# Scan input product kept in a two-bank PSUM tile; expert up-projection on two alternating banks, with the activation engine's unit order rearranged

A Trainium2 kernel in raw Bass, reviewed for correctness before it was run.

## The reference

~~~python
import numpy as np
import jax
import jax.numpy as jnp
def _softmax(x, axis=-1):
    return jax.nn.softmax(x, axis=axis)
def _gelu(x):
    return jax.nn.gelu(x, approximate=True)
def _silu(x):
    return jax.nn.silu(x)
def _sigmoid(x):
    return jax.nn.sigmoid(x)
def _layernorm(x, axis=-1, eps=1e-05):
    m = jnp.mean(x, axis=axis, keepdims=True)
    v = jnp.var(x, axis=axis, keepdims=True)
    return (x - m) / jnp.sqrt(v + eps)
def _scatter_add(tgt, idx, src, axis=0):
    return tgt.at[idx].add(src)
def _segment_sum(src, seg, n):
    return jax.ops.segment_sum(src, seg, n)
kernel_name = 'mk_prb_d1_jaxref_r4_8826d1'
def setup_inputs(seed: int=0):
    np.random.seed(seed)
    _w = jnp.asarray
    def _L0_attn_setup():
        import jax, jax.numpy as jnp
        import numpy as np
        DT_RANK = 64
        D_STATE = 16
        DIM_INNER = 256
        IN_FEATURES = 256
        def _combine(c1, c2):
            a1, b1 = c1
            a2, b2 = c2
            return (a1 * a2, a2 * b1 + b2)
        key = jax.random.key(seed)
        ks = jax.random.split(key, 4)
        B, L = (4, 512)
        x = jax.random.normal(ks[0], (B, L, IN_FEATURES), dtype=jnp.float32)
        W_deltaBC = jax.random.normal(ks[1], (DT_RANK + 2 * D_STATE, IN_FEATURES), dtype=jnp.float32) / np.sqrt(IN_FEATURES)
        W_dt = jax.random.normal(ks[2], (DIM_INNER, DT_RANK), dtype=jnp.float32) / np.sqrt(DT_RANK)
        b_dt = jax.random.normal(ks[3], (DIM_INNER,), dtype=jnp.float32) * 0.01
        A_log = jnp.log(jnp.tile(jnp.arange(1, D_STATE + 1, dtype=jnp.float32), (DIM_INNER, 1)))
        D_param = jnp.ones((DIM_INNER,), dtype=jnp.float32)
        return {'x': x, 'W_deltaBC': W_deltaBC, 'W_dt': W_dt, 'b_dt': b_dt, 'A_log': A_log, 'D_param': D_param}
    _L0_attn_in = _L0_attn_setup()
    def _L0_ffn_setup():
        import jax, jax.numpy as jnp
        import numpy as np
        B, S, H, E, K, F = (4, 512, 256, 8, 128, 1024)
        key = jax.random.key(seed)
        k0, k1, k2, k3 = jax.random.split(key, 4)
        sc = lambda d: 1.0 / np.sqrt(d).astype(np.float32)
        return {'x': jax.random.normal(k0, (B, S, H), jnp.float32), 'Wg': jax.random.normal(k1, (E, H), jnp.float32) * sc(H), 'W1': jax.random.normal(k2, (E, H, F), jnp.float32) * sc(H), 'b1': jnp.zeros((E, F), jnp.float32), 'W2': jax.random.normal(k3, (E, F, H), jnp.float32) * sc(F), 'b2': jnp.zeros((E, H), jnp.float32)}
    _L0_ffn_in = _L0_ffn_setup()
    _d = {'L0_attn_x': _L0_attn_in['x'], 'L0_attn_W_deltaBC': _L0_attn_in['W_deltaBC'], 'L0_attn_W_dt': _L0_attn_in['W_dt'], 'L0_attn_b_dt': _L0_attn_in['b_dt'], 'L0_attn_A_log': _L0_attn_in['A_log'], 'L0_attn_D_param': _L0_attn_in['D_param'], 'L0_ffn_Wg': _L0_ffn_in['Wg'], 'L0_ffn_W1': _L0_ffn_in['W1'], 'L0_ffn_b1': _L0_ffn_in['b1'], 'L0_ffn_W2': _L0_ffn_in['W2'], 'L0_ffn_b2': _L0_ffn_in['b2']}
    _x0 = _d['L0_attn_x']
    _d['L0_attn_x'] = jax.random.normal(jax.random.fold_in(jax.random.key(seed), 1), (32, 512, 256), dtype=_x0.dtype)
    del _x0
    return _d
def reference(L0_attn_x, L0_attn_W_deltaBC, L0_attn_W_dt, L0_attn_b_dt, L0_attn_A_log, L0_attn_D_param, L0_ffn_Wg, L0_ffn_W1, L0_ffn_b1, L0_ffn_W2, L0_ffn_b2):
    def _L0_attn_ref(x, W_deltaBC, W_dt, b_dt, A_log, D_param):
        import jax, jax.numpy as jnp
        import numpy as np
        DT_RANK = 64
        D_STATE = 16
        DIM_INNER = 256
        IN_FEATURES = 256
        def _combine(c1, c2):
            a1, b1 = c1
            a2, b2 = c2
            return (a1 * a2, a2 * b1 + b2)
        deltaBC = x @ W_deltaBC.T
        delta, Bmat, Cmat = jnp.split(deltaBC, [DT_RANK, DT_RANK + D_STATE], axis=-1)
        delta = jax.nn.softplus(delta @ W_dt.T + b_dt)
        A = -jnp.exp(A_log)
        D = D_param
        deltaA = jnp.exp(delta[..., None] * A)
        BX = delta[..., None] * Bmat[:, :, None, :] * x[..., None]
        _, hs = jax.lax.associative_scan(_combine, (deltaA, BX), axis=1)
        y = jnp.einsum('blds,bls->bld', hs, Cmat) + D * x
        return y
    def _L0_ffn_ref(x, Wg, W1, b1, W2, b2):
        import jax, jax.numpy as jnp
        import numpy as np
        B, S, H, E, K, F = (4, 512, 256, 8, 128, 1024)
        b, s, h = x.shape
        logits = jnp.einsum('bsh,eh->bse', x, Wg)
        Sm = jnp.swapaxes(jax.nn.softmax(logits, axis=-1), 1, 2)
        G, I = jax.lax.top_k(Sm, K)
        ex = jnp.take_along_axis(x[:, None, :, :], I[..., None], axis=2)
        h1 = jax.nn.gelu(jnp.einsum('bekh,ehf->bekf', ex, W1) + b1[None, :, None, :])
        out = jnp.einsum('bekf,efh->bekh', h1, W2) + b2[None, :, None, :]
        out = G[..., None] * out
        new_x = jnp.zeros_like(x).at[jnp.arange(b)[:, None, None], I].add(out)
        return new_x
    x = L0_attn_x
    xn = _layernorm(x, axis=-1)
    x = x + _L0_attn_ref(xn, L0_attn_W_deltaBC, L0_attn_W_dt, L0_attn_b_dt, L0_attn_A_log, L0_attn_D_param) + _L0_ffn_ref(xn, L0_ffn_Wg, L0_ffn_W1, L0_ffn_b1, L0_ffn_W2, L0_ffn_b2)
    return x
_drawn_inputs = setup_inputs
def setup_inputs(seed=0):
    import zlib
    import numpy as np
    out = dict(_drawn_inputs(seed))
    spreads = {'L0_attn_D_param': (1.0, 0.2), 'L0_ffn_b1': (0.0, 0.8), 'L0_ffn_b2': (0.0, 0.764)}
    factors = {'L0_attn_b_dt': 8.0}
    for name, (base, spread) in spreads.items():
        noise = np.random.default_rng([zlib.crc32(name.encode()), seed]).standard_normal(out[name].shape)
        drawn = base * np.exp(spread * noise) if base else spread * noise
        out[name] = jnp.asarray(drawn.astype(out[name].dtype))
    for name, factor in factors.items():
        out[name] = (out[name] * factor).astype(out[name].dtype)
    return out
~~~

## The kernel before

This version passed the check below.

Parts that the change does not touch are left out, as marked.

~~~python
import numpy as np
import concourse.bass as bass
from concourse import mybir
from contextlib import ExitStack
F32 = mybir.dt.float32
BF16 = mybir.dt.bfloat16
F32R = mybir.dt.float32r
U32 = mybir.dt.uint32
I32 = mybir.dt.int32
ALU = mybir.AluOpType
ACT = mybir.ActivationFunctionType
AX = mybir.AxisListType
P = 128
NB, T, D = 32, 512, 256
R, N = 64, 16
E, K, F = 8, 128, 1024
TC, HC, FC = T // P, D // P, F // P
BC = R + 2 * N
HALF = NB // 2
UB = 2
UT = UB * K
SLOTS = 4
STEPS = N // SLOTS
BODY = 4
BU = BODY * SLOTS
NJ = NB // BODY
NU = NB * SLOTS
LATE = 6
W1_PARTS = 4
EPS = 1e-5
GATE = 4
ROWS = 2 * GATE
EARLY = tuple(range(HALF + ROWS + 2, NB + 3)) + (NB + 4, NB + 6)
LEAD = len(EARLY)
# ... lines 35 to 39 left out
def build(nc, x, wdbc, wdt, bdt, alog, dpar, wg, w1, b1, w2, b2, out):
    ctx = ExitStack()
    with ctx:
        def sb(name, shape, dt=F32):
            return ctx.enter_context(nc.sbuf_tensor(name, shape, dt))
        def bank(name):
            return ctx.enter_context(nc.psum_tensor(name, [P, 512], F32))
        def sem(name):
            return ctx.enter_context(nc.semaphore(name))
        xn_rows = nc.dram_tensor("xn_rows", [NB * T, D], F32, kind="Internal").ap()
        xn_cols = nc.dram_tensor("xn_cols", [NB, P, HC, T], F32, kind="Internal").ap()
# ... lines 51 to 107 left out
        def small(*shape):
            n = int(np.prod(shape))
            at[0] += n
            t = hflat[:, at[0] - n:at[0]]
            return t.rearrange("p (a b) -> p a b", a=shape[0]) if len(shape) == 2 else t.rearrange(
                "p (a b c) -> p a b c", a=shape[0], b=shape[1])
        probs = small(TC, NB, E)
# ... lines 115 to 118 left out
        wg_wide = small(HC * GATE, GATE * E)
        lgt = small(1, T)[0:GATE * E, 0]
        work = prod[:, 0, :, :]
        vals, idx_f = small(2, K), small(2, K)
        idx_u = small(2, K).bitcast(U32)
        row_i = sb("row_i", [P, 2], I32)
        row_f = sb("row_f", [P, 2])
        b2_f = prod[0:E, 1, 0, 0:D]
        b2_hi, b2_mid, b2_lo = (prod[0:E, 1, 1, i * D // 2:(i + 1) * D // 2].bitcast(BF16) for i in range(3))
        bank_b, bank_c = bank("bank_b"), bank("bank_c")
        bank_o = bank("bank_o")
        bank_t = bank("bank_t")
        bank_l = [bank(f"bank_l{i}") for i in range(4)]
        params_in = sem("params_in")
        b1_in = sem("b1_in")
        ident_made = sem("ident_made")
        pick_made = sem("pick_made")
        row_made = sem("row_made")
        consts_set = sem("consts_set")
        zero_set = sem("zero_set")
        wide_set = sem("wide_set")
        a_exp = sem("a_exp")
        a_made = sem("a_made")
        wdt_split = sem("wdt_split")
        b2_step = sem("b2_step")
# ... lines 144 to 223 left out
        def _(sp):
            def held(sem, value):
                wait(sp, sem, value)
                if not isinstance(value, int):
                    sp.sem_inc(turn["sp"], 1)
            def load_w1(e, hc, ge):
                held(w1_lo_done, ge * W1_PARTS + hc * (W1_PARTS // 2))
                sp.dma_start(w1_raw[:], w1_tiles[e][:, hc]).then_inc(w1_in, 16)
            def load_w2(e, par, free):
                held(down_done, free)
                sp.dma_start(w2_sb[:, par], w2_tiles[e]).then_inc(w2_in[par], 16)
            def rows(q):
                for r in range(ROWS):
# ... lines 237 to 242 left out
                    if there(b - 4, NB):
                        held(xnt_done, b * 2 - 6)
                        sp.dma_start(xn_cols[b - 4], xtr[:, r % 2]).then_inc(cols_out[r % 2], 16)
            both(rows, NB // ROWS)(sp)
            held(b2_step, 5)
            for row, part in enumerate((b2_hi, b2_mid, b2_lo)):
                sp.dma_start(b2_all[row:row + 1, :].rearrange("p (e d) -> p e d", e=E), part).then_inc(b2_moved, 16)
            load_w1(0, 1, 0)
            load_w2(0, 0, 0)
            for r in range(2):
                held(cols_out[r], 16 * NB // 2)
            for b in range(2):
                sp.dma_start(xnt[:, b], xn_cols[b]).then_inc(xnt_in[b], 16)
            def residual(part):
                rows = slice(part * UB, part * UB + UB)
                sp.dma_start(out[rows], x[rows]).then_inc(resid_out[part * UB // HALF], 16)
            for part in range(4):
                residual(part)
# ... lines 261 to 294 left out
        def _(pool):
            nc.gpsimd.memset(ident[:], 0.0).then_inc(ident_made, 1)
            nc.gpsimd.memset(neg_half[:], -0.5).then_inc(consts_set, 1)
            pool.wait_ge(ident_made, 1)
# ... lines 299 to 302 left out
            for part in range(3):
                pool.wait_ge(pick_made, part + 1)
                nc.gpsimd.affine_select(out=pick[:], in_=pick[:], compare_op=ALU.not_equal, fill=1.0,
                                        base=-32 * part, pattern=[[-1, 2 * N]],
                                        channel_multiplier=1).then_inc(pick_made, 1)
            def split_w1(ge, par, hc, piece):
                pool.wait_ge(w1_hi_done, ge * HC + hc + 1)
                w = F * HC // W1_PARTS
                cols = slice(piece * w, (piece + 1) * w)
# ... lines 312 to 346 left out
            def main(j):
                for k in range(BU):
# ... lines 349 to 354 left out
                    for i in range(STEPS):
                        n = sl * STEPS + i
                        s = b * N + n
                        if there(b, NB):
                            pool.wait_ge(prod_done, s + 1)
                            if n == 0:
                                pool.wait_ge(skip_done, b + 1)
# ... lines 362 to 376 left out
                        if i in (1, 2) and there(u - 2, NU):
# ... lines 378 to 380 left out
                            wait(pool, scattered, u * 32 - 64 + 16 * c)
                            wait(pool, y_added, b * 16 - (32 if sl == 0 else 16))
                            so = 2 * ((sl + 2) % SLOTS) + c
                            pool.sem_inc(turn["pool"], 1)
# ... lines 385 to 389 left out
                        if i == 3 and sl == 0 and there(b - 2, NB):
                            pool.wait_ge(yrow_done, b * 2 - 2)
                            if isinstance(u, int):
                                pool.wait_ge(scattered, 32 * min(u - 1, NU))
                            else:
                                pool.wait_ge(scattered, u * 32 - 32)
# ... lines 396 to 398 left out
        def _(act):
# ... lines 400 to 403 left out
            for half in range(2):
                act.dma_start(b1_all[:, half], b1).then_inc(b1_in, 16)
            def round_w1(ge, par, hc, used):
                act.wait_ge(w1_in, (ge * HC + hc) * 16 + 16)
                wait(act, up_done, used)
                nc.scalar.copy(w1_hi[:, par, hc], w1_raw[:]).then_inc(w1_hi_done, 1)
            def rows(q):
                for r in range(ROWS):
                    b = q * ROWS + r
                    g, gq = q * 2 + r // GATE, r // GATE % 2
                    if isinstance(q, int) and b == 5:
                        act.wait_ge(params_in, 16 * 7)
                        nc.scalar.activation(a_sb[:], a_sb[:], ACT.Exp).then_inc(a_exp, 1)
                        nc.scalar.copy(wdt_hi[:], wdt_sb[:]).then_inc(wdt_split, 1)
                    if isinstance(q, int) and b == HALF + ROWS + 1:
                        act.wait_ge(probs_tr, 1)
                        nc.scalar.copy(work[:, 0], bank_b[:]).then_inc(work_in, 1)
                    if isinstance(q, int) and b == NB:
                        round_w1(0, 0, 0, 0)
                    if there(b - 1, NB):
                        i4 = (r - 1) % 4
                        act.wait_ge(shift_done, b)
                        wait(act, rows_out[i4], (q * 2 + (r - 1) // 4) * 16)
                        wait(act, xn_tr, b - 4)
                        for c in range(TC):
                            i = nc.scalar.activation(xno[:, i4, c], xin[:, i4, c], ACT.Identity,
                                                     bias=shift[:, i4, c:c + 1], scale=rstd[:, i4, c:c + 1])
                        i.then_inc(xn_done, 1)
                    if there(b - 2, NB):
                        par = r % 2
                        act.wait_ge(xn_tr, b - 1)
                        wait(act, cols_out[par], (q * (ROWS // 2) + (r - 2) // 2) * 16)
                        wait(act, logits_done, b - 3)
                        for hc in range(HC):
                            nc.scalar.copy(xtr[:, par, hc], bank_l[2 * par + hc][:]).then_inc(xnt_done, 1)
                    if r % GATE == 1 and there(g - 2, NB // GATE):
                        act.wait_ge(lsh_done, g - 1)
                        nc.scalar.activation(lexp[:, gq], lsh[:, gq], ACT.Exp).then_inc(lexp_done, 1)
            both(rows, NB // ROWS)(act)
            def take_bc(nb):
                act.wait_ge(bc_proj, nb)
                wait(act, hi_moved, nb * 16 - 16)
                nc.scalar.copy(bc_hi[64:96, :], bank_t[64:96, :]).then_inc(hi_done, 1)
                wait(act, z_done, nb * 2 - 2)
                nc.scalar.copy(low_hi[:], bank_t[0:R, :]).then_inc(low_hi_done, 1)
            def take_yrow(half, taken, added):
                act.wait_ge(y_tr, taken)
                wait(act, y_added, added)
                nc.scalar.copy(yrow[:, 2 * half:2 * half + 2], bank_t[:].rearrange("p (c d) -> p c d", c=2)).then_inc(yrow_done, 1)
            def take_mid(nb):
                act.wait_ge(rest_done, nb)
                wait(act, mid_moved, nb * 16 - 16)
                wait(act, lo_done, nb - 1)
                nc.scalar.copy(bc_mid[64:96, :], bc_rest[64:96, :]).then_inc(mid_done, 1)
            def take_z(nb, par, dt):
                act.wait_ge(z_done, nb * 2 - 1 + dt)
                wait(act, delta_done, nb - 1)
                wait(act, du_done, nb - 2)
                wait(act, decay_done, (nb - 2) * 2 * N)
                nc.scalar.activation(zabs[:, dt], bank_t[:], ACT.Abs, bias=bdt_sb[:, dt:dt + 1]).then_inc(z_taken, 1)
                nc.scalar.activation(delta[:, par, dt], bank_t[:], ACT.Relu, bias=bdt_sb[:, dt:dt + 1]).then_inc(z_taken, 1)
            def softplus_exp(nb):
                act.wait_ge(z_taken, nb * 4)
                nc.scalar.activation(zabs[:], zabs[:], ACT.Exp, scale=-1.0).then_inc(sp_step, 1)
            def softplus_ln(nb):
                act.wait_ge(sp_step, nb * 2 - 1)
                nc.scalar.activation(zabs[:], zabs[:], ACT.Ln, bias=1.0).then_inc(sp_step, 1)
            def skip_term(par, loaded, used):
                act.wait_ge(xnt_in[par], loaded)
                wait(act, sum_done, used)
                for dt in range(HC):
                    i = nc.scalar.activation(skip[:, dt], xnt[:, par, dt], ACT.Copy, scale=dpar_sb[:, dt:dt + 1])
                i.then_inc(skip_done, 1)
            def decays(par, dpar_, sl, free, nb):
                act.wait_ge(delta_done, nb)
                wait(act, scan_done, free)
                for i in range(STEPS):
                    n = sl * STEPS + i
                    for dt in range(HC):
                        nc.scalar.activation(decay[:, par, i, dt, 1:T], delta[:, dpar_, dt, 1:T], ACT.Exp,
                                             scale=a_sb[:, dt, n:n + 1]).then_inc(decay_done, 1)
            def take_ext(k, nu, used):
                act.wait_ge(ex_tr, nu)
                wait(act, up_done, used)
                nc.scalar.copy(ext_hi[:, k % 2], bank_t[:].rearrange("p (c t) -> p c t", c=HC)).then_inc(ext_hi_done, 1)
            act.wait_ge(probs_tr, 2)
            nc.scalar.copy(work[:, 1], bank_l[1][:]).then_inc(work_in, 1)
            act.wait_ge(a_made, 1)
            for par in range(2):
                act.wait_ge(cols_out[par], 16 * NB // 2)
            act.wait_ge(logits_done, NB)
            skip_term(0, 16, 0)
            take_bc(1)
            take_mid(1)
            for dt in range(HC):
                take_z(1, 0, dt)
            softplus_exp(1)
            softplus_ln(1)
            round_w1(0, 0, 1, 0)
            act.wait_ge(zero_set, 1)
            decays(0, 0, 0, 0, 1)
# ... lines 505 to 508 left out
            def main(j):
                for k in range(BU):
                    m, sl = k // SLOTS, k % SLOTS
                    u, b = j * BU + k, j * BODY + m
                    e2 = k // 8
                    if k % 8 == 0 and there(u, NU):
                        wait(act, down_done, u - 8)
                        nc.scalar.copy(b1_st[:, e2], b1_all[:, :, :].rearrange("p a f -> p (a f)")[:, bass.ds(j * 2 * FC + e2 * FC, FC)]).then_inc(staged, 1)
                        nc.scalar.copy(b2_st[:, e2], b2_all[:, bass.ds((j * 2 + e2) % E * D, D)]).then_inc(staged, 1)
                    if sl == 0 and there(b, NB):
                        nc.scalar.copy(gate_st[:, m], gate_all[:, bass.ds(b * 8, 8)]).then_inc(gates_staged, 1)
                    if there(u - 2, NU):
                        act.wait_ge(down_done, u - 1)
                        wait(act, scattered, u * 32 - 96)
                        gm = ((k - 2) // SLOTS) % BODY
                        act.wait_ge(gates_staged, b + (1 if sl >= 2 else 0))
                        for i in range(UB):
                            col = 2 * ((sl + 2) % SLOTS) + i
                            nc.scalar.activation(og[:, k % 2, i], bank_o[:, i * D:(i + 1) * D], ACT.Copy,
                                                 scale=gate_st[:, gm, col:col + 1]).then_inc(og_done, 1)
                    if there(b, NB) and there(b + 1, NB):
                        if sl == 3:
                            skip_term((m + 1) % 2, (j * 2 + (m + 1) // 2 + 1) * 16, b * N + 1)
                        if sl == 2:
                            take_z(b + 2, (m + 1) % 2, 1)
                            softplus_exp(b + 2)
                    if sl == 3 and there(b - 1, NB):
                        take_yrow(0, b * 2 - 1, b * 16 - 16)
                    if there(u + 1, NU):
                        nd = ((k + 1) // SLOTS) % 2
                        decays((k + 1) % 2, nd, (sl + 1) % SLOTS, u * 4, b + (2 if sl == 3 else 1))
                        take_ext(k + 1, u + 2, u * 4)
                    if there(b, NB) and there(b + 1, NB):
                        if sl == 1:
                            take_mid(b + 2)
                        if sl == 2:
                            softplus_ln(b + 2)
                    if sl == 0 and there(u, NU - BU // 2):
                        round_w1(j * 2 + e2 + 1, (e2 + 1) % 2, m % 2, (u - k % 8) * 4)
                    if there(u, NU):
                        act.wait_ge(staged, j * 4 + 2 * e2 + 2)
                        wait(act, down_done, u - 1)
                        for f in range(FC):
                            if f % 2 == 0:
                                act.wait_ge(up_done, u * 4 + f // 2 + 1)
                            nc.scalar.activation(hid[:, k % 2, f], bank_l[f // 2][:, (f % 2) * UT:(f % 2 + 1) * UT],
                                                 ACT.Gelu_apprx_tanh, bias=b1_st[:, e2, f:f + 1]).then_inc(gelu_done, 1)
                    if there(b, NB) and there(b + 1, NB):
                        if sl == 0:
                            take_bc(b + 2)
                        if sl == 1:
                            take_z(b + 2, (m + 1) % 2, 0)
                    if sl == 3 and there(b - 1, NB):
                        take_yrow(1, b * 2, b * 16 - 16)
            both(main, NJ)(act)
        @block.vector
        def _(dve):
            nc.vector.memset(ones3[:], 1.0).then_inc(consts_set, 1)
            nc.vector.memset(wg_wide, 0.0).then_inc(wide_set, 1)
            dve.wait_ge(row_made, 1)
# ... lines 569 to 572 left out
            dve.wait_ge(row_made, 3)
            nc.vector.tensor_scalar(row_f[:, 1:2], row_f[:, 0:1], float(HALF * T), None, ALU.add).then_inc(row_made, 1)
            ops, last = 0, [0, 0]
            def top_round(half, t):
                nonlocal ops
                v8, i8, w = vals[:, half, 8 * t:8 * t + 8], idx_u[:, half, 8 * t:8 * t + 8], work[:, half]
                if t:
                    dve.wait_ge(round_op, last[half])
                nc.vector.max(v8, w).then_inc(round_op, 1)
                dve.wait_ge(round_op, ops + 1)
# ... lines 583 to 586 left out
            def parameters():
# ... lines 588 to 597 left out
                for hc in range(HC):
                    for place in range(GATE):
                        dve.wait_ge(wide_set, 1)
                        nc.vector.tensor_copy(wg_wide[:, hc * GATE + place, place * E:(place + 1) * E], wg_sb[:, hc]).then_inc(wide_set, 1)
            def rows(q):
                for r in range(ROWS):
# ... lines 604 to 647 left out
                    if there(b, NB):
                        dve.wait_ge(mv_done, b * TC + TC)
                        nc.vector.tensor_scalar(vare[:, i4], mv[:, i4, :, 1], EPS, None, ALU.add).then_inc(vare_done, 1)
                    if isinstance(q, int) and b == 2:
                        parameters()
# ... lines 653 to 671 left out
            def ext_low(k, nu, used):
                dve.wait_ge(ext_hi_done, nu)
                wait(dve, up_done, used)
                nc.vector.tensor_tensor(ext_lo[:, k % 2], bank_t[:].rearrange("p (c t) -> p c t", c=HC),
                                        ext_hi[:, k % 2].bitcast(F32), ALU.subtract).then_inc(ext_lo_done, 1)
            def take_delta(nb, par):
                dve.wait_ge(sp_step, nb * 2)
                nc.vector.tensor_tensor(delta[:, par], delta[:, par], zabs[:], ALU.add).then_inc(delta_done, 1)
            def take_du(nb, par, loaded):
                dve.wait_ge(delta_done, nb)
                dve.wait_ge(xnt_in[par], loaded)
                nc.vector.tensor_tensor(du[:, par], delta[:, par], xnt[:, par], ALU.mult).then_inc(du_done, 1)
            def multiply_b(s, place, par, b):
                dve.wait_ge(b_ready, s + 1)
                dve.wait_ge(du_done, b + 1)
                wait(dve, prod_done, s - 1)
                nc.vector.tensor_tensor(state[:, place], du[:, par], bank_b[:][:, None, :].broadcast_to([P, HC, T]),
                                        ALU.mult).then_inc(bx_done, 1)
            def picks_numbered(half):
                dve.wait_ge(round_op, last[half])
                nc.vector.tensor_scalar(idx_f[:, half], idx_u[:, half], row_f[:, half:half + 1], None,
                                        ALU.add).then_inc(picks, 1)
            def picks_out(half):
                dve.wait_ge(picks_tr, half + 1)
                for dst, part in ((idx_all, 0), (gate_all, 1)):
                    nc.vector.tensor_copy(dst[:, half * P:(half + 1) * P].rearrange("p (e b) -> p b e", e=E),
                                          bank_l[3 * half][:, part * P:(part + 1) * P].rearrange("p (b e) -> p b e", e=E)
                                          ).then_inc(picks_done, 1)
            dve.wait_ge(a_exp, 1)
            nc.vector.tensor_scalar(a_sb[:], a_sb[:], -1.0, None, ALU.mult).then_inc(a_made, 1)
            dve.wait_ge(wdt_split, 1)
            nc.vector.tensor_tensor(wdt_lo[:], wdt_sb[:], wdt_hi[:].bitcast(F32), ALU.subtract).then_inc(wdt_split, 1)
            dve.wait_ge(row_made, 4)
            for r in range(4):
                dve.wait_ge(rows_out[r], 16 * NB // 4)
            dve.wait_ge(xn_tr, NB)
            nc.vector.memset(decay[:, :, :, :, 0:1], 0.0).then_inc(zero_set, 1)
            between = {1: lambda: take_rest(1), 2: lambda: take_low(1), 3: lambda: take_lo(1, 0, 0), 9: lambda: take_delta(1, 0),
                       10: lambda: take_du(1, 0, 16)}
            dve.wait_ge(work_in, 2)
            for t in range(K // 8):
                if LEAD + t < K // 8:
                    top_round(0, LEAD + t)
                if LEAD + t == K // 8:
                    picks_numbered(0)
                if t in between:
                    between[t]()
                top_round(1, t)
                if LEAD + t == K // 8:
                    picks_out(0)
            picks_numbered(1)
            dve.wait_ge(b2_moved, 16 * 3)
            multiply_b(0, 0, 0, 0)
            ext_low(0, 1, 0)
            picks_out(1)
            def main(j):
                for k in range(BU):
                    m, sl = k // SLOTS, k % SLOTS
                    u, b = j * BU + k, j * BODY + m
                    if not there(b, NB):
                        continue
                    par = m % 2
                    for i in range(STEPS):
                        n = sl * STEPS + i
                        s = b * N + n
                        if sl == 1 and i == 0 and there(b + 1, NB):
                            take_rest(b + 2)
                        if sl == 1 and i == 1 and there(b + 1, NB):
                            take_low(b + 2)
                        dve.wait_ge(decay_done, s * 2 + 2)
                        dve.wait_ge(bx_done, s + 1)
                        h = state[:, i % 2].rearrange("p c t -> p (c t)")
                        nc.vector.tensor_tensor_scan(h, decay[:, k % 2, i].rearrange("p c t -> p (c t)"), h, 0.0,
                                                     ALU.mult, ALU.add).then_inc(scan_done, 1)
                        if there(s + 1, NB * N):
                            multiply_b(s + 1, (i + 1) % 2, par if n < N - 1 else 1 - par, b if n < N - 1 else b + 1)
                        dve.wait_ge(c_ready, s + 1)
                        wait(dve, sum_done, s - 3)
                        dve.wait_ge(scan_done, s + 1)
                        nc.vector.tensor_tensor(prod[:, i], state[:, i % 2], bank_c[:][:, None, :].broadcast_to([P, HC, T]),
                                                ALU.mult).then_inc(prod_done, 1)
                        if i == 2 and there(u + 1, NU):
                            ext_low(k + 1, u + 2, u * 4)
                        if sl == 1 and i == 3 and there(b + 1, NB):
                            take_lo(b + 2, (m + 1) % 2, b * N)
                        if sl == 2 and i == 3 and there(b + 1, NB):
                            take_delta(b + 2, (m + 1) % 2)
                        if sl == 3 and i == 2 and there(b + 1, NB):
                            take_du(b + 2, (m + 1) % 2, (j * 2 + (m + 1) // 2 + 1) * 16)
            both(main, NJ)(dve)
        @block.tensor
        def _(pe):
            pe.wait_ge(ident_made, 2)
            def probs_lines(half, bank_, groups):
                pe.wait_ge(probs_done, groups)
                for c in range(TC):
                    i = nc.tensor.transpose(bank_[:, c * P:(c + 1) * P],
                                            probs[:, c, half * HALF:(half + 1) * HALF, :].rearrange("p b e -> p (b e)"), ident[:])
                i.then_inc(probs_tr, 1)
            def rows(q):
                for r in range(ROWS):
                    b = q * ROWS + r
                    par = r % 2
                    if isinstance(q, int) and b == HALF + ROWS:
                        probs_lines(0, bank_b, HALF // GATE)
                    if there(b, NB):
                        pe.wait_ge(xn_done, b + 1)
                        wait(pe, xnt_done, b * 2 - 2)
                        for hc in range(HC):
                            for c in range(TC):
                                i = nc.tensor.transpose(bank_l[2 * par + hc][:, c * P:(c + 1) * P],
                                                        xno[:, r % 4, c, hc * P:(hc + 1) * P], ident[:])
                        i.then_inc(xn_tr, 1)
                    if there(b - 1, NB):
                        pp, place = (r - 1) % 2, (r - 1) % GATE
                        lg = (bank_o, bank_c)[(r - 1) // GATE % 2]
                        pe.wait_ge(xnt_done, b * 2)
                        if place == 0:
                            wait(pe, lgt_done, q * 2 + (r - 1) // GATE - 1)
                        if isinstance(q, int) and b == 1:
                            pe.wait_ge(wide_set, 1 + HC * GATE)
                        for hc in range(HC):
                            i = nc.tensor.matmul(lg[0:GATE * E, :], wg_wide[:, hc * GATE + place], xtr[:, pp, hc],
                                                 start=(place == 0 and hc == 0), stop=(place == GATE - 1 and hc == HC - 1))
                        i.then_inc(logits_done, 1)
                    g = q * 2 + r // GATE
                    if r % GATE == 1 and there(g - 1, NB // GATE):
# ... lines 799 to 801 left out
                        for c in range(TC):
                            i = nc.tensor.transpose(bank_t[:, c * GATE * E:(c + 1) * GATE * E], lgt[:, c * P:(c + 1) * P],
                                                    ident[0:GATE * E, 0:GATE * E])
                        i.then_inc(lg_tr, 1)
# ... lines 806 to 812 left out
            def expand(nb, dt):
# ... lines 814 to 817 left out
                nc.tensor.matmul(bank_t[:], wdt_hi[:, cols], low_lo[:], start=False, stop=False)
                nc.tensor.matmul(bank_t[:], wdt_lo[:, cols], low_hi[:], start=False, stop=True).then_inc(z_done, 1)
            def chosen_columns(k, count, taken):
                pe.wait_ge(gathered[k % 2], count)
# ... lines 822 to 826 left out
                o.then_inc(ex_tr, 1)
            def y_rows(par, half):
                for c in (2 * half, 2 * half + 1):
                    for dt in range(HC):
# ... lines 831 to 833 left out
            def spread_b(s, n, par):
                wait(pe, bx_done, s)
                nc.tensor.matmul(bank_b[:], pick[:, n:n + 1].broadcast_to([3 * 2 * N, P]), bcs[:, par],
                                 start=True, stop=True).then_inc(b_ready, 1)
            def stack_whole(b):
# ... lines 839 to 842 left out
            pe.wait_ge(consts_set, 2)
            probs_lines(1, bank_l[1], NB // GATE)
            project(1, 0, 16)
            pe.wait_ge(hi_done, 1)
            pe.wait_ge(rest_done, 1)
            pe.wait_ge(wdt_split, 2)
            expand(1, 0)
            pe.wait_ge(z_taken, 2)
            expand(1, 1)
            pe.wait_ge(work_in, 2)
            def picks_lines(half):
                pe.wait_ge(picks, half + 1)
                nc.tensor.transpose(bank_l[3 * half][:, 0:P], idx_f[:, half], ident[:])
                nc.tensor.transpose(bank_l[3 * half][:, P:2 * P], vals[:, half], ident[:]).then_inc(picks_tr, 1)
            picks_lines(0)
            stack_whole(0)
            spread_b(0, 0, 0)
            pe.wait_ge(z_taken, 4)
            chosen_columns(0, 32, 0)
            picks_lines(1)
            def main(j):
                for k in range(BU):
                    m, sl = k // SLOTS, k % SLOTS
                    u, b = j * BU + k, j * BODY + m
                    e2, le2 = k // 8, ((k - 1) // 8) % 2
                    for q in range(2 * STEPS):
                        s = u * STEPS + q // 2
                        n = sl * STEPS + q // 2
                        if there(b, NB):
                            if q % 2 == 0 and there(s + 1, NB * N):
                                if n == N - 1:
                                    stack_whole(b + 1)
                                spread_b(s + 1, (n + 1) % N, m % 2 if n < N - 1 else (m + 1) % 2)
                            if q % 2 == 1:
                                wait(pe, prod_done, s)
                                nc.tensor.matmul(bank_c[:], pick[:, N + n:N + n + 1].broadcast_to([3 * 2 * N, P]),
                                                 bcs[:, m % 2], start=True, stop=True).then_inc(c_ready, 1)
# ... lines 880 to 882 left out
                        if q == 0 and sl == 3 and there(b - 1, NB):
                            pe.wait_ge(sum_done, b * N)
                            y_rows((m - 1) % 2, 0)
                        if q == 3 and there(u + 1, NU):
                            if sl == 1 and there(b + 1, NB):
                                pe.wait_ge(low_lo_done, b + 2)
                                pe.wait_ge(rest_done, b + 2)
                            if sl == 2 and there(b + 1, NB):
                                pe.wait_ge(z_taken, b * 4 + 8)
                            if sl == 3 and there(b - 1, NB):
                                pe.wait_ge(yrow_done, b * 2 - 1)
                            if sl == 0 and there(b - 2, NB):
                                pe.wait_ge(yrow_done, b * 2 - 2)
                            chosen_columns(k + 1, (j * 8 + (k + 1) // 2 + 1) * 32, u + 1)
                        if q < 4 and there(u, NU):
                            if q == 0:
                                pe.wait_ge(ext_lo_done, u + 1)
                                if k % 8 == 0:
                                    pe.wait_ge(w1_lo_done, (j * 2 + e2 + 1) * W1_PARTS)
                            wait(pe, gelu_done, u * 8 - 8 + 2 * q + 2)
                            if isinstance(u, int) and u == 0 and q == 0:
                                pe.wait_ge(picks_done, 2)
                            if isinstance(u, int) and u == 0 and q == 3:
                                pe.wait_ge(picks_done, 4)
                            for f in (2 * q, 2 * q + 1):
                                for hc in range(HC):
                                    for w, m_ in ((w1_hi, ext_hi), (w1_hi, ext_lo), (w1_lo, ext_hi)):
                                        i = nc.tensor.matmul(bank_l[q][:, (f % 2) * UT:(f % 2 + 1) * UT],
                                                             w[:, e2, hc, f * P:(f + 1) * P], m_[:, k % 2, hc],
                                                             start=(hc == 0 and w is w1_hi and m_ is ext_hi),
                                                             stop=(hc == HC - 1 and w is w1_lo))
                            i.then_inc(up_done, 1)
                        if q >= 4 and there(u - 1, NU):
                            if q == 4:
                                wait(pe, og_done, u * 2 - 2)
                                pe.wait_ge(gelu_done, u * 8)
                                if k % 8 == 1:
                                    pe.wait_ge(w2_in[e2], j * 16 + 16)
                                    pe.wait_ge(staged, j * 4 + 2 * e2 + 2)
                            c = (q - 4) // 2
                            o = bank_o[:, c * D:(c + 1) * D]
                            if q % 2 == 0:
                                nc.tensor.matmul(o, ones3[:], b2_st[:, le2], start=True, stop=False)
                            for f in range(4 * (q % 2), 4 * (q % 2) + 4):
                                i = nc.tensor.matmul(o, hid[:, (k - 1) % 2, f, c * K:(c + 1) * K], w2_sb[:, le2, f],
                                                     start=False, stop=(f == FC - 1))
                            if q == 7:
                                i.then_inc(down_done, 1)
                        if q == LATE:
                            if there(u + 1, NU):
# ... lines 933 to 943 left out
_NAMES = ["x", "wdbc", "wdt", "bdt", "alog", "dpar", "wg", "w1", "b1", "w2", "b2"]
def kernel(**inputs):
# ... lines 946 to 963 left out
    for name in _NAMES:
        a = np.ascontiguousarray(laid[name])
        arrays[f"in_{name}"] = a
        args.append(nc.dram_tensor(f"in_{name}", a.shape, mybir.dt.from_np(a.dtype), kind="ExternalInput").ap())
    out = nc.dram_tensor("out_0", (NB, T, D), F32, kind="ExternalOutput").ap()
# ... lines 969 to 972 left out
~~~

## The change

The product delta·x·B moves from the SBUF `state` buffer to a PSUM tile `bank_x` spanning two banks, and the scan reads it from there and writes only `state`. To free those banks, the expert up-projection alternates between two banks instead of four, so GELU pairs 0 and 1 hand their banks back to the tensor engine within the same unit. ScalarE now runs the GELU pairs early in a unit, with `take_mid`, `round_w1` and `take_ext` between them and the decay exponentials after them. `take_delta` moves one step later on VectorE to match.

~~~diff
--- before.py
+++ after.py
@@ -127,9 +127,11 @@
         b2_hi, b2_mid, b2_lo = (prod[0:E, 1, 1, i * D // 2:(i + 1) * D // 2].bitcast(BF16) for i in range(3))
         bank_b, bank_c = bank("bank_b"), bank("bank_c")
         bank_o = bank("bank_o")
         bank_t = bank("bank_t")
-        bank_l = [bank(f"bank_l{i}") for i in range(4)]
+        bank_x = ctx.enter_context(nc.psum_tensor("bank_x", [P, HC * T], F32))
+        bank_l = [bank("bank_l0"), bank("bank_l1")]
+        tr_banks = bank_l + [bank_x[:, 0:T], bank_x[:, T:2 * T]]
         params_in = sem("params_in")
         b1_in = sem("b1_in")
         ident_made = sem("ident_made")
         pick_made = sem("pick_made")
@@ -434,9 +436,9 @@
                         act.wait_ge(xn_tr, b - 1)
                         wait(act, cols_out[par], (q * (ROWS // 2) + (r - 2) // 2) * 16)
                         wait(act, logits_done, b - 3)
                         for hc in range(HC):
-                            nc.scalar.copy(xtr[:, par, hc], bank_l[2 * par + hc][:]).then_inc(xnt_done, 1)
+                            nc.scalar.copy(xtr[:, par, hc], tr_banks[2 * par + hc][:, 0:T]).then_inc(xnt_done, 1)
                     if r % GATE == 1 and there(g - 2, NB // GATE):
                         act.wait_ge(lsh_done, g - 1)
                         nc.scalar.activation(lexp[:, gq], lsh[:, gq], ACT.Exp).then_inc(lexp_done, 1)
             both(rows, NB // ROWS)(act)
@@ -481,8 +483,16 @@
                     n = sl * STEPS + i
                     for dt in range(HC):
                         nc.scalar.activation(decay[:, par, i, dt, 1:T], delta[:, dpar_, dt, 1:T], ACT.Exp,
                                              scale=a_sb[:, dt, n:n + 1]).then_inc(decay_done, 1)
+            def gelus(u, j, k, e2, pair):
+                if pair == 0:
+                    act.wait_ge(staged, j * 4 + 2 * e2 + 2)
+                    wait(act, down_done, u - 1)
+                act.wait_ge(up_done, u * 4 + pair + 1)
+                for f in (2 * pair, 2 * pair + 1):
+                    nc.scalar.activation(hid[:, k % 2, f], bank_l[pair % 2][:, (f % 2) * UT:(f % 2 + 1) * UT],
+                                         ACT.Gelu_apprx_tanh, bias=b1_st[:, e2, f:f + 1]).then_inc(gelu_done, 1)
             def take_ext(k, nu, used):
                 act.wait_ge(ex_tr, nu)
                 wait(act, up_done, used)
                 nc.scalar.copy(ext_hi[:, k % 2], bank_t[:].rearrange("p (c t) -> p c t", c=HC)).then_inc(ext_hi_done, 1)
@@ -530,31 +540,27 @@
                         if sl == 3:
                             skip_term((m + 1) % 2, (j * 2 + (m + 1) // 2 + 1) * 16, b * N + 1)
                         if sl == 2:
                             take_z(b + 2, (m + 1) % 2, 1)
-                            softplus_exp(b + 2)
                     if sl == 3 and there(b - 1, NB):
                         take_yrow(0, b * 2 - 1, b * 16 - 16)
+                    for pair in range(FC // 2):
+                        if there(u, NU):
+                            gelus(u, j, k, e2, pair)
+                        if pair == 1 and sl == 1 and there(b, NB) and there(b + 1, NB):
+                            take_mid(b + 2)
+                        if pair == 1 and sl == 0 and there(u, NU - BU // 2):
+                            round_w1(j * 2 + e2 + 1, (e2 + 1) % 2, m % 2, (u - k % 8) * 4)
+                        if pair == 2 and there(u + 1, NU):
+                            take_ext(k + 1, u + 2, u * 4)
+                    if sl == 2 and there(b, NB) and there(b + 1, NB):
+                        softplus_exp(b + 2)
                     if there(u + 1, NU):
                         nd = ((k + 1) // SLOTS) % 2
                         decays((k + 1) % 2, nd, (sl + 1) % SLOTS, u * 4, b + (2 if sl == 3 else 1))
-                        take_ext(k + 1, u + 2, u * 4)
                     if there(b, NB) and there(b + 1, NB):
-                        if sl == 1:
-                            take_mid(b + 2)
                         if sl == 2:
                             softplus_ln(b + 2)
-                    if sl == 0 and there(u, NU - BU // 2):
-                        round_w1(j * 2 + e2 + 1, (e2 + 1) % 2, m % 2, (u - k % 8) * 4)
-                    if there(u, NU):
-                        act.wait_ge(staged, j * 4 + 2 * e2 + 2)
-                        wait(act, down_done, u - 1)
-                        for f in range(FC):
-                            if f % 2 == 0:
-                                act.wait_ge(up_done, u * 4 + f // 2 + 1)
-                            nc.scalar.activation(hid[:, k % 2, f], bank_l[f // 2][:, (f % 2) * UT:(f % 2 + 1) * UT],
-                                                 ACT.Gelu_apprx_tanh, bias=b1_st[:, e2, f:f + 1]).then_inc(gelu_done, 1)
-                    if there(b, NB) and there(b + 1, NB):
                         if sl == 0:
                             take_bc(b + 2)
                         if sl == 1:
                             take_z(b + 2, (m + 1) % 2, 0)
@@ -680,13 +686,14 @@
             def take_du(nb, par, loaded):
                 dve.wait_ge(delta_done, nb)
                 dve.wait_ge(xnt_in[par], loaded)
                 nc.vector.tensor_tensor(du[:, par], delta[:, par], xnt[:, par], ALU.mult).then_inc(du_done, 1)
-            def multiply_b(s, place, par, b):
+            bx = bank_x[:, :].rearrange("p (c t) -> p c t", c=HC)
+            def multiply_b(s, par, b):
                 dve.wait_ge(b_ready, s + 1)
                 dve.wait_ge(du_done, b + 1)
-                wait(dve, prod_done, s - 1)
-                nc.vector.tensor_tensor(state[:, place], du[:, par], bank_b[:][:, None, :].broadcast_to([P, HC, T]),
+                wait(dve, scan_done, s)
+                nc.vector.tensor_tensor(bx, du[:, par], bank_b[:][:, None, :].broadcast_to([P, HC, T]),
                                         ALU.mult).then_inc(bx_done, 1)
             def picks_numbered(half):
                 dve.wait_ge(round_op, last[half])
                 nc.vector.tensor_scalar(idx_f[:, half], idx_u[:, half], row_f[:, half:half + 1], None,
@@ -694,9 +701,9 @@
             def picks_out(half):
                 dve.wait_ge(picks_tr, half + 1)
                 for dst, part in ((idx_all, 0), (gate_all, 1)):
                     nc.vector.tensor_copy(dst[:, half * P:(half + 1) * P].rearrange("p (e b) -> p b e", e=E),
-                                          bank_l[3 * half][:, part * P:(part + 1) * P].rearrange("p (b e) -> p b e", e=E)
+                                          bank_l[half][:, part * P:(part + 1) * P].rearrange("p (b e) -> p b e", e=E)
                                           ).then_inc(picks_done, 1)
             dve.wait_ge(a_exp, 1)
             nc.vector.tensor_scalar(a_sb[:], a_sb[:], -1.0, None, ALU.mult).then_inc(a_made, 1)
             dve.wait_ge(wdt_split, 1)
@@ -720,9 +727,9 @@
                 if LEAD + t == K // 8:
                     picks_out(0)
             picks_numbered(1)
             dve.wait_ge(b2_moved, 16 * 3)
-            multiply_b(0, 0, 0, 0)
+            multiply_b(0, 0, 0)
             ext_low(0, 1, 0)
             picks_out(1)
             def main(j):
                 for k in range(BU):
@@ -739,13 +746,14 @@
                         if sl == 1 and i == 1 and there(b + 1, NB):
                             take_low(b + 2)
                         dve.wait_ge(decay_done, s * 2 + 2)
                         dve.wait_ge(bx_done, s + 1)
-                        h = state[:, i % 2].rearrange("p c t -> p (c t)")
-                        nc.vector.tensor_tensor_scan(h, decay[:, k % 2, i].rearrange("p c t -> p (c t)"), h, 0.0,
+                        wait(dve, prod_done, s - 1)
+                        nc.vector.tensor_tensor_scan(state[:, i % 2].rearrange("p c t -> p (c t)"),
+                                                     decay[:, k % 2, i].rearrange("p c t -> p (c t)"), bank_x[:, :], 0.0,
                                                      ALU.mult, ALU.add).then_inc(scan_done, 1)
                         if there(s + 1, NB * N):
-                            multiply_b(s + 1, (i + 1) % 2, par if n < N - 1 else 1 - par, b if n < N - 1 else b + 1)
+                            multiply_b(s + 1, par if n < N - 1 else 1 - par, b if n < N - 1 else b + 1)
                         dve.wait_ge(c_ready, s + 1)
                         wait(dve, sum_done, s - 3)
                         dve.wait_ge(scan_done, s + 1)
                         nc.vector.tensor_tensor(prod[:, i], state[:, i % 2], bank_c[:][:, None, :].broadcast_to([P, HC, T]),
@@ -753,9 +761,9 @@
                         if i == 2 and there(u + 1, NU):
                             ext_low(k + 1, u + 2, u * 4)
                         if sl == 1 and i == 3 and there(b + 1, NB):
                             take_lo(b + 2, (m + 1) % 2, b * N)
-                        if sl == 2 and i == 3 and there(b + 1, NB):
+                        if sl == 3 and i == 0 and there(b + 1, NB):
                             take_delta(b + 2, (m + 1) % 2)
                         if sl == 3 and i == 2 and there(b + 1, NB):
                             take_du(b + 2, (m + 1) % 2, (j * 2 + (m + 1) // 2 + 1) * 16)
             both(main, NJ)(dve)
@@ -778,9 +786,9 @@
                         pe.wait_ge(xn_done, b + 1)
                         wait(pe, xnt_done, b * 2 - 2)
                         for hc in range(HC):
                             for c in range(TC):
-                                i = nc.tensor.transpose(bank_l[2 * par + hc][:, c * P:(c + 1) * P],
+                                i = nc.tensor.transpose(tr_banks[2 * par + hc][:, c * P:(c + 1) * P],
                                                         xno[:, r % 4, c, hc * P:(hc + 1) * P], ident[:])
                         i.then_inc(xn_tr, 1)
                     if there(b - 1, NB):
                         pp, place = (r - 1) % 2, (r - 1) % GATE
@@ -851,10 +859,10 @@
             expand(1, 1)
             pe.wait_ge(work_in, 2)
             def picks_lines(half):
                 pe.wait_ge(picks, half + 1)
-                nc.tensor.transpose(bank_l[3 * half][:, 0:P], idx_f[:, half], ident[:])
-                nc.tensor.transpose(bank_l[3 * half][:, P:2 * P], vals[:, half], ident[:]).then_inc(picks_tr, 1)
+                nc.tensor.transpose(bank_l[half][:, 0:P], idx_f[:, half], ident[:])
+                nc.tensor.transpose(bank_l[half][:, P:2 * P], vals[:, half], ident[:]).then_inc(picks_tr, 1)
             picks_lines(0)
             stack_whole(0)
             spread_b(0, 0, 0)
             pe.wait_ge(z_taken, 4)
@@ -898,17 +906,17 @@
                             if q == 0:
                                 pe.wait_ge(ext_lo_done, u + 1)
                                 if k % 8 == 0:
                                     pe.wait_ge(w1_lo_done, (j * 2 + e2 + 1) * W1_PARTS)
-                            wait(pe, gelu_done, u * 8 - 8 + 2 * q + 2)
+                            wait(pe, gelu_done, u * 8 + 2 * q - 2)
                             if isinstance(u, int) and u == 0 and q == 0:
                                 pe.wait_ge(picks_done, 2)
-                            if isinstance(u, int) and u == 0 and q == 3:
+                            if isinstance(u, int) and u == 0 and q == 1:
                                 pe.wait_ge(picks_done, 4)
                             for f in (2 * q, 2 * q + 1):
                                 for hc in range(HC):
                                     for w, m_ in ((w1_hi, ext_hi), (w1_hi, ext_lo), (w1_lo, ext_hi)):
-                                        i = nc.tensor.matmul(bank_l[q][:, (f % 2) * UT:(f % 2 + 1) * UT],
+                                        i = nc.tensor.matmul(bank_l[q % 2][:, (f % 2) * UT:(f % 2 + 1) * UT],
                                                              w[:, e2, hc, f * P:(f + 1) * P], m_[:, k % 2, hc],
                                                              start=(hc == 0 and w is w1_hi and m_ is ext_hi),
                                                              stop=(hc == HC - 1 and w is w1_lo))
                             i.then_inc(up_done, 1)
~~~

## The check

The check is the build for the chip, then a run in the instruction-level simulator with its race detector on. The run must end, and the outputs must be finite and agree with the reference within bounds. The ways it can end:

A. it passes
B. a data race: two accesses to the same memory (SBUF, PSUM or DRAM) that nothing orders, a PSUM bank conflict among them
C. a semaphore race: a wait that different increments can meet, or an increment or clear that is not ordered with a wait and can change what the wait sees
D. deadlock or hang: instructions wait on each other for ever, whether the build finds the cycle, the simulator stops, or the run times out
E. NaN or inf turns up in an output or on the way
F. wrong values: finite, but they differ from the reference by more than the check allows
G. a read of memory that was never written or still holds another tile's data, or an access out of bounds
H. the build refuses the kernel: no space, an operand or instruction that the hardware rules do not allow, or a check of the builder such as low-precision accumulation
I. the chip stops the program with an error

## The review, before the run

**PSUM space and operands.** `bank_b`, `bank_c`, `bank_o` and `bank_t` take four banks, `bank_x` (1024 fp32, 4 KiB) takes two, and `bank_l` takes two. That is eight, the whole of PSUM. `multiply_b` has one PSUM input (`bank_b`) and an fp32 PSUM output. The scan has one PSUM input (`bank_x`) and its decay in SBUF. The Trainium skill's PSUM page allows one PSUM tensor input per VectorE instruction, so both are legal. No matmul or transpose output crosses a bank.

**`bank_x`, startup.** It serves as the odd-parity transpose pair. PE waits `xnt_done` ≥ 2·NB before its last logits, so ScalarE's reads are over before `spread_b(0, 0, 0)` raises `b_ready`. The first `multiply_b` waits for that.

**`bank_x`, main loop.** Only VectorE touches it.
- The scan waits `bx_done` ≥ s+1.
- `multiply_b(s+1)` waits `scan_done` ≥ s+1.
- The scan's write of `state[:, i % 2]` waits `prod_done` ≥ s-1, which covers the read by product s-2.

**`bank_l`.** Pair p uses bank p%2, with eight `gelu_done` increments per unit. The wait is 8u+2q-2.

| q | wait | what it proves |
|---|---|---|
| 0 | 8u-2 | pair 2 of u-1 read (bank 0) |
| 1 | 8u | pair 3 of u-1 read (bank 1) |
| 2 | 8u+2 | pair 0 of u read |
| 3 | 8u+4 | pair 1 of u read |

All four are exact. At u=0 the values -2 and 0 have precedents in the old formula.

**Pick lines.** Half 1 moved to bank 1. `pe.wait_ge(work_in, 2)` orders it after ScalarE's copy of the probabilities. The up-projection's q=1 waits `picks_done` ≥ 4 before overwriting, and q=0 waits 2.

**New coupling inside a unit.** PE's q=2 now needs GELU pair 0 of the same unit.
- ScalarE's earlier work there waits on `down_done` ≥ u-1 (PE unit u-1), old scatters, `y_tr` (q=0, sl 3) and, at sl 2, `z_done`.
- `take_ext` after pair 2 needs `ex_tr` from q=3. The transpose precedes q=3's matmuls, and q=2 needs only pair 0.
- At sl 1, q=3 waits `low_lo_done`, which VectorE raises at i=1 after product 4u. Of the other engines' work in unit u, that needs only PE's steps through q=1; the decays were made in unit u-1.
- PE's q=6 work on `bank_t` appears to wait for `ext_lo_done` u+2. VectorE raises that at i=2 after q=5's `bank_c`. This is acyclic.

**Decays last.** Unit u+1's decays follow GELU 3 of u. PE unit u needs only decays issued in unit u-1. At sl 3 they need `delta_done` ≥ b+2. `take_delta` now runs at sl 3, i=0, and waits on `softplus_ln` from sl 2. `take_du` at i=2 and the next batch's `multiply_b` at i=3 still follow it.

**Reused buffers.**
- `hid`: pair 0 waits `down_done` ≥ u-1, so unit u-2 has finished.
- `ext_hi`: waits `up_done` ≥ 4u.
- `w1_hi`: waits for all of the previous expert's units.
- `zabs`: guarded by `delta_done` ≥ nb-1.
- The startup scratch under `hid` is dead once `up_done` ≥ 1, because PE has passed `picks_lines(1)`.

**Numerics.** The product stays fp32 and the scan's arithmetic is unchanged. `decay[..., 0]` is still zeroed, so each row of T restarts. Every column of `bank_x` is written before it is read.

**Least trusted: `round_w1` ahead of `take_ext` in an sl 0 unit.** It waits `w1_in`. If SP's unseen loop queued `load_w2`, waiting on a `down_done` raised at q=7 of the same unit, ahead of that W1 load, a cycle would close: q=6 needs `take_ext`, which now follows the rounding. The startup issues W1 first and then W2, and the W1 load depends only on splits of the previous piece, so the benign order is likely. The other unseen place is `expand(b+2, 1)`. It must come before q=2's up-projection; the adjacent `y_rows` block at q=0 suggests it does.

Chances: A 74%, B 5%, C 2%, D 10%, E 1%, F 3%, G 1%, H 3%, I 1%.

Forecast: A.

## The result

The version passed the check. It also gave the right result on a Trainium2 chip.

## An earlier try

An earlier version of this change failed with a data race:

~~~text
RaceCondition: Single-core race (core 0)
WRITE(bank_x) without proper synchronization with prior op READ(bank_x) which is DVE instruction #499, but this WRITE is only synchronized with DVE instructions through #495.
Prior Instruction I-6622 : DVE TensorScalarPtr wait:S[bx_done]>=1 out=[dt.float32@state_set:[[2048, 128], [1, 1024]]] in=[dt.float32@decay_set:[[8192, 128], [1, 1024]], 0, dt.float32@bank_x_set:[[1024, 128], [1, 1024]]] op0=AluOpType.mult reverse0=False op1=AluOpType.add reverse1=False apply_transpose=False is_tensor_scalar_addr=False is_scalar_tensor_tensor=True is_tensor_tensor_scan=True negate_second_output=False  update:S[scan_done]++1
Current Instruction I-6625 : DVE TensorTensor wait:S[du_done]>=1 out=[dt.float32@bank_x_set:[[1024, 128], [1, 1024]]] in=[dt.float32@du_set:[[2048, 128], [1, 1024]], dt.float32@bank_b_set:[[512, 128], [0, 2], [1, 512]]] op=AluOpType.mult  update:S[bx_done]++1
~~~

From that version to this one:

~~~diff
--- before.py
+++ after.py
@@ -685,18 +685,19 @@
                 nc.vector.tensor_tensor(delta[:, par], delta[:, par], zabs[:], ALU.add).then_inc(delta_done, 1)
             def take_du(nb, par, loaded):
                 dve.wait_ge(delta_done, nb)
                 dve.wait_ge(xnt_in[par], loaded)
                 nc.vector.tensor_tensor(du[:, par], delta[:, par], xnt[:, par], ALU.mult).then_inc(du_done, 1)
             bx = bank_x[:, :].rearrange("p (c t) -> p c t", c=HC)
             def multiply_b(s, par, b):
                 dve.wait_ge(b_ready, s + 1)
                 dve.wait_ge(du_done, b + 1)
+                wait(dve, scan_done, s)
                 nc.vector.tensor_tensor(bx, du[:, par], bank_b[:][:, None, :].broadcast_to([P, HC, T]),
                                         ALU.mult).then_inc(bx_done, 1)
             def picks_numbered(half):
                 dve.wait_ge(round_op, last[half])
                 nc.vector.tensor_scalar(idx_f[:, half], idx_u[:, half], row_f[:, half:half + 1], None,
                                         ALU.add).then_inc(picks, 1)
             def picks_out(half):
                 dve.wait_ge(picks_tr, half + 1)
                 for dst, part in ((idx_all, 0), (gate_all, 1)):
~~~

## Which parts matter

Each of these was run through the same check:

- the change without its part at lines 485 to 537 (from `def take_ext(k, nu, used):`) of the kernel before: deadlocked ("DeadlockException: Deadlock detected! / simulate(): machine quiescent with 31 timeline(s) still parked — deadlock: /   core 0 I-305: parked on SemWait { wait: SyncWait { sync_type: semaphore, id: 150, ant_name: Some("hi_done"), wait_mode: sem_ge_imm, wait_value: Some(2), wait_reg: None }, receive_overhead_ns: 0 }")
- the change without its part at lines 540 to 698 (from `take_ext(k + 1, u + 2, u * 4)`) of the kernel before: was refused by the build ("IndexError: list index out of range /   line 400, in build: @block.scalar /   line 583, in _: both(main, NJ)(act)")
- the change without its part at lines 855 to 910 (from `nc.tensor.transpose(bank_l[3 * half][:, 0:P], idx_f[:, half], ident[:]`) of the kernel before: was refused by the build ("IndexError: list index out of range /   line 977, in kernel: build(nc, *args, out) /   line 770, in build: @block.tensor")

## Why

**`bank_x`: one buffer where there were two.** Before, `multiply_b(s + 1, ...)` wrote the other half of `state`, and `wait(dve, prod_done, s - 1)` protected it. Now every product lands in one tile, and the scan of step s is its reader. The write of step s+1 follows that scan directly in VectorE's program.

The line that orders the two is `wait(dve, scan_done, s)`. With s+1 passed as the argument, it asks for s+1 scans.

The earlier try decides this place. It lacked only that line, and the check reported a WRITE of `bank_x` against the scan's READ. The scan in the message waits `bx_done` ≥ 1. Since scan s waits `bx_done` ≥ s+1, it is step 0, and the next write to `bank_x` is `multiply_b` for step 1. Both instructions are on VectorE, so program order was not accepted as synchronisation. `b_ready` gave no help: `spread_b` waits for `bx_done`, not for the scan.

**`state` and the scan's input.** Scan s reads `bank_x` after `dve.wait_ge(bx_done, s + 1)`. It overwrites `state[:, i % 2]`, which product s-2 read, after `wait(dve, prod_done, s - 1)`. By the printed waits the second order also follows through `c_ready`: product s-1 waits for a matmul that itself waits `prod_done` ≥ s-1. Whether the explicit wait could go was not run.

**Two up-projection banks.** Pair q of unit u reuses bank q%2 after pair q-2. The wait `u * 8 + 2 * q - 2` gives 8u-2, 8u, 8u+2 and 8u+4, each exactly the end of that earlier pair's two GELUs. The old value, 8u+2q-6, would let q=2 start at 8u-2, before pair 0 of unit u had been read from bank 0 (not run).

**ScalarE's order.** PE's q=2 now needs GELU pair 0 of the same unit, and `ex_tr` reaches u+2 only at q=3, later in PE's program. In the old ScalarE order, `take_ext(k + 1, u + 2, u * 4)` came before the GELUs. With two banks, ScalarE would wait there for q=3 while PE stood at q=2 waiting for the GELU behind it. Moving `take_ext` after pair 2 avoids this. That exact slip was not run.

The run without lines 485 to 537 is coarser. It loses `gelus` and the pair loop while the old block stays deleted, so no printed line raises `gelu_done` any more. In PE's code, q=2 of unit 0 waits for 2. In ScalarE's code, `take_bc(2)`, the next printed raise of `hi_done`, stands at the end of unit 0 and waits `bc_proj` ≥ 2. The reported waiter wants `hi_done` ≥ 2. That fits PE stopping before it projects batch 2, but the place of that projection is not printed.

**Pick lines.** Half 1 now sits in bank 1, so `picks_done` ≥ 4 moved to q=1. Left at q=3, the q=1 matmuls could overwrite the lines before `picks_out(1)` reads them (not run).

**The two refused builds** show only that these two users of `bank_l` had to follow the shorter list. The old GELU block reaches index 2 at f=4, and the old `picks_lines(1)` asks for index 3. They do not test the new wait values.

**Not settled.** No run isolates the `gelu_done` formula, the `take_delta` move, or the place of `round_w1` and `take_mid`. For these the passing check and the counts are the evidence. SP's load order in the main loop is not printed.

## On a chip

The chip run is reported as right, but how often it was repeated is not shown. The check counts a PSUM bank conflict that nothing orders as a data race, and it reported none. The Trainium skill's page "PSUM — Partial Sum Buffer" says that when two engines meet in one bank and quadrant the hardware raises an error and does not arbitrate; here the semaphore lines in the code keep ScalarE's GELU reads and the matmul writes of the same `bank_l` bank apart.

## The review in hindsight

The forecast was right, and the deciding step was the `bank_x` list: "`multiply_b(s+1)` waits `scan_done` ≥ s+1". That is the very order whose absence failed the earlier try. The review worked out the argument shift, and named a wait for this order rather than VectorE's program order. The `gelu_done` table and the remark that `take_ext` needs q=3 while q=2 needs only pair 0 settled two further doubts that the printed code could settle.

The remark on startup scratch "under `hid`" rests on an aliasing that the printed lines do not show. The 10% for D fits the two unprinted places that the review named, SP's loop and `expand(b+2, 1)`, and the pass shows that neither closed a cycle.

## What to carry to other kernels

When a double-buffered result moves to a single buffer, list its readers afresh: the wait that guarded the old pair may not guard the new tile, and the earlier try shows that the check did not accept program order on one VectorE queue between a reader and the next writer. When a list of banks shrinks, follow every user of it, startup uses included; two runs were refused for an old index. Recount each producer's wait against the GELU or copy that now frees its bank, and see that the consumer stands ahead of anything that waits for the producer's later steps.
